# A change to a kernel

A Trainium2 kernel in raw Bass. Each change is traced through the code before it is run; then its result is given, and at the end why.

## The inputs

The reference program's inputs, by name, type and shape:

~~~text
x: float32 [4, 512, 256]
ctx_1024: float32 [4, 512, 256]
fside_BxSxS2_0: float32 [4, 512, 512]
mask_BxS2_ik0: int32 [4, 512]
g_xattn: float32 [2]
g_ffn: float32 [2]
L0_xattn_WQ_w: float32 [256, 256]
L0_xattn_WQ_b: float32 [256]
L0_xattn_WK_w: float32 [256, 256]
L0_xattn_WK_b: float32 [256]
L0_xattn_WV_w: float32 [256, 256]
L0_xattn_WV_b: float32 [256]
L0_xattn_WO_w: float32 [256, 256]
L0_xattn_WO_b: float32 [256]
L0_ffn_w_q: float32 [256, 512]
L0_ffn_w_k: float32 [256, 512]
L0_ffn_w_gate: float32 [256, 64]
L0_ffn_value_experts: float32 [8, 8, 256, 64]
L0_ffn_output_experts: float32 [8, 8, 64, 256]
L1_xattn_ln_gamma: float32 [256]
L1_xattn_ln_beta: float32 [256]
L1_xattn_w_q: float32 [256, 1024]
L1_xattn_w_kv: float32 [256, 2048]
L1_xattn_w_out: float32 [1024, 256]
L1_xattn_b_out: float32 [256]
L1_xattn_gate: float32 [1]
L1_ffn_w_q: float32 [2048, 256]
L1_ffn_keys: float32 [8, 64, 2, 128]
L1_ffn_expert_down: float32 [4096, 256]
L1_ffn_expert_up: float32 [4096, 256]
L1_ffn_norm_w: float32 [256]
~~~

## The kernel

This version passes the check below. Parts that the changes do not touch are left out, as marked.

~~~python
from contextlib import ExitStack
import numpy as np
import concourse.bass as bass
from concourse import mybir
F32 = mybir.dt.float32
BF16 = mybir.dt.bfloat16
I32 = mybir.dt.int32
U32 = mybir.dt.uint32
ALU = mybir.AluOpType
ACT = mybir.ActivationFunctionType
AX = mybir.AxisListType
P = 128
B, S, D = 4, 512, 256
QT = S // P
KC = D // P
# ... lines 16 to 18 left out
class Signal:
    def __init__(self, nc, ctx, name, per):
        self.sem = ctx.enter_context(nc.semaphore(name))
# ... lines 22 to 32 left out
class Attention:
    def __init__(self, heads, dk, group, causal=False):
        self.heads, self.dk, self.group, self.causal = heads, dk, group, causal
# ... lines 36 to 38 left out
        self.groups = heads // group
# ... lines 40 to 44 left out
    def unit(self, u):
        g, r = divmod(u, self.group_units)
        n, j = divmod(r, self.group)
        return g, self.order[n], j, g * self.group + j
    def column(self, u):
        g, qt, j, _ = self.unit(u)
        return g * self.group_units + qt * self.group + j
    def opens_group(self, u):
        return u % self.group_units == self.group - 1
# ... lines 54 to 57 left out
A_ = Attention(16, 16, 4)
B_ = Attention(8, 64, 2, causal=True)
C_ = Attention(16, 64, 2)
EB, HB = 8, 8
HD, NK, TOP = 8, 64, 8
NSEL = HD * TOP
EHI, ELO = 128, 32
def build(nc, a, out):
    with ExitStack() as ctx:
        def sb(name, shape, dt=F32):
            return ctx.enter_context(nc.sbuf_tensor(name, shape, dt))
        def sem(name):
            return ctx.enter_context(nc.semaphore(name))
        banks = ctx.enter_context(nc.psum_tensor("banks", [P, 8, 512], F32))
        bank = [banks[:, i, :] for i in range(8)]
        m = {"out": out, "stored_tiles": 0, "stores": 0}
        m["bank"], m["banks"] = bank, banks
        m["x"] = sb("x", [P, B * QT, D])
        m["ident"] = sb("ident", [P, P])
        m["gates"] = sb("gates", [P, 8])
        m["cols"] = sb("cols", [P, 32])
        m["tick"], m["ticks"] = sb("tick", [P, TICKS]), 0
        m["big1"] = sb("big1", [P, 8192])
        m["big2"] = sb("big2", [P, 8192])
        m["wab"] = sb("wab", [P, 5248])
        m["wc"] = sb("wc", [P, 8192])
        m["work"] = sb("work", [P, 18800])
        s = {n: sem(n) for n in ("x_loaded", "identity_made", "wb_loaded",
# ... lines 86 to 91 stand in the diff
            m[name + ".turned"] = turned
            m[name + ".norm"] = Norm(nc, ctx, m, name, small, second, QT, stage, (turned, KC))
        a_attention(nc, a, m)
# ... lines 95 to 98 left out
def carve(m, key="work"):
    at = [0]
    region = m[key]
    def take(*shape):
        n = int(np.prod(shape))
        v = region[:, at[0]:at[0] + n]
        at[0] += n
        if len(shape) == 2:
            v = v.rearrange("p (a b) -> p a b", b=shape[1])
        elif len(shape) == 3:
            v = v.rearrange("p (a b c) -> p a b c", b=shape[1], c=shape[2])
        return v
    return take
def weight_views(m):
    ta = carve(m, "wab")
    v = {}
    v["A.wq"], v["A.wk"], v["A.wv"] = ta(KC, 256), ta(KC, 256), ta(KC, 256)
    v["A.wo"], v["A.bo"], v["free"] = ta(KC, 256), ta(256), ta(768)
    v["B.gate"], v["B.wq"], v["B.wk"] = ta(KC, HB * EB), ta(KC, 512), ta(KC, 512)
    tc = carve(m, "big1")
    v["C.wq"], v["C.wk"], v["C.wv"] = tc(KC, 1024), tc(KC, 1024), tc(KC, 1024)
    v["C.wo"] = tc(8, 256)
    return v
def fetch_c(eng, a, m):
    s, v = m["s"], weight_views(m)
    eng.dma_start(c_context(m), a["ctxT"].rearrange("(c p) n -> p c n", p=P)).then_inc(s["c_ctx_loaded"], 16)
    for w, key in (("C.wq", "L1_xattn_w_q"), ("C.wk", "C.wk"), ("C.wv", "C.wv"), ("C.wo", "L1_xattn_w_out")):
# ... lines 126 to 132 left out
def fetch_d(eng, a, m):
    s = m["s"]
    wq, keysT, _ = d_views(m)
    eng.dma_start(wq, a["L1_ffn_w_q"].rearrange("(n p) d -> p n d", p=P)).then_inc(s["dq_loaded"], 16)
    eng.dma_start(keysT, a["D.keysT"]).then_inc(s["dq_loaded"], 16)
    m["d_fetched"] = True
def epilogue(nc, out, m):
    tiles = out.rearrange("b (t p) d -> p (b t) d", p=P)
    stored, first = m["s"]["stored"], m["stored_tiles"]
    with nc.Block() as block:
        @block.sync
        def _(eng):
            eng.dma_start(tiles[:, first:, :], m["x"][:, first:, :]).then_inc(stored, 16)
            eng.wait_ge(stored, 16 * (m["stores"] + 1))
class Norm:
    def __init__(self, nc, ctx, m, name, take, second=None, tiles=QT, xstage=None, staged_used=None):
# ... lines 149 to 168 left out
    def on_vector(self, eng, b, part):
# ... lines 170 to 180 left out
        if kind == "add eps" and r == 0:
            eng.wait_ge(self.step.sem, self.step.at(b, base))
            eng.tensor_scalar(self.ve, var, self.eps[0], None, ALU.add).then_inc(self.eps_added.sem, 1)
        if kind == "add eps" and r == 1:
# ... lines 185 to 188 left out
            eng.tensor_scalar(self.ve, self.t2, self.eps[1], None, ALU.add).then_inc(self.eps_added.sem, 1)
        if kind == "root":
# ... lines 191 to 198 left out
            eng.tensor_scalar(self.t1, self.t2, -0.5, 1.5, ALU.mult, ALU.add).then_inc(self.step.sem, 1)
# ... lines 200 to 219 left out
def c_attention(nc, a, m):
    A = C_
    s, v = m["s"], weight_views(m)
    banks, ident, x = m["banks"], m["ident"], m["x"]
    SB = [banks[:, 2 * i:2 * i + 2, :] for i in range(2)]
    TB = [banks[:, 4 + i, :] for i in range(2)]
    FB = [banks[:, 6 + i, :] for i in range(2)]
    wq, wk, wv, wo = (v["C." + w] for w in ("wq", "wk", "wv", "wo"))
    gate = m["gates"][:, 5:6]
    take = carve(m)
    DK, T, PAIR = A.dk, A.tiles, 2
    NS, ON = 4, 12
# ... lines 232 to 234 left out
    xstage, xnT = take(QT, D), [take(KC, S) for _ in range(2)]
    qT, kT = take(2, S), take(2, S)
    prob = take(NS * PAIR, S)
    onorm = take(ON, S)
    y, bo = take(2, D), take(D)
    low, rowsum, rinv = take(NS, PAIR), take(NS, PAIR), take(NS, PAIR)
    CW, HALF = 512, P // 2
    with ExitStack() as ctx:
        def sig(what, per):
            return Signal(nc, ctx, f"C_{what}", per)
        bo_loaded = ctx.enter_context(nc.semaphore("C_bo_loaded"))
# ... lines 246 to 262 left out
        with nc.Block() as block:
            @block.sync
            def _(eng):
# ... lines 266 to 271 left out
            def _(eng):
# ... lines 273 to 425 left out
            def _(eng):
# ... lines 427 to 450 left out
                def take_out(b, t):
# ... lines 452 to 454 left out
                    eng.activation(onorm[:, (b * T + t) % ON, :], FB[0], ACT.Copy).then_inc(on_ready.sem, 1)
# ... lines 456 to 488 left out
            def _(eng):
                def take_x(b, c):
# ... lines 491 to 493 left out
                    eng.tensor_scalar(xnT[b % 2][:, c, :], FB[0] if b == 0 and c == 0 else FB[1], m["cols"][:, 4 + c:5 + c],
                                      m["cols"][:, 6 + c:7 + c], ALU.mult, ALU.add).then_inc(xt_ready.sem, 1)
# ... lines 496 to 500 left out
                def take_queries(b, t):
# ... lines 502 to 504 left out
                    eng.tensor_scalar(qT[:, t % 2, :], FB[1], DK ** -0.5, None, ALU.mult).then_inc(q_ready.sem, 1)
                def lowest(n):
# ... lines 507 to 509 left out
                    eng.tensor_reduce(low[:, n % NS, :], SB[n % 2], AX.X, ALU.max, negate=True).then_inc(low_ready.sem, 1)
# ... lines 511 to 525 left out
                def update(b, qt, bank):
                    eng.wait_ge(out_made.sem, out_made.at(b, qt + 1))
                    eng.tensor_tensor(y[:, qt % 2, :], bank[:, 0:D], bo, ALU.add).then_inc(y_ready.sem, 1)
                    eng.wait_ge(y_ready.sem, y_ready.at(b, qt + 1))
                    xt = x[:, b * QT + qt, :]
                    eng.scalar_tensor_tensor(out=xt, in0=y[:, qt % 2, :], scalar=gate, in1=xt,
                                             op0=ALU.mult, op1=ALU.add).then_inc(turn_done.sem, 1)
# ... lines 533 to 540 left out
                for b, t, u, n in bursts():
# ... lines 542 to 551 left out
                    if u == 1 and b > 0 and 1 <= t <= 4:
                        update(b - 1, t - 1, FB[1])
# ... lines 554 to 562 left out
                for qt in range(QT):
                    update(B - 1, qt, FB[(qt + 1) % 2])
def b_attention(nc, a, m):
    A = B_
    s, v = m["s"], weight_views(m)
    banks, ident, x = m["banks"], m["ident"], m["x"]
    SB, TB = [banks[:, i, :] for i in range(2)], [banks[:, 2 + i, :] for i in range(2)]
    XO, PB, FB = [banks[:, 4 + i, :] for i in range(2)], banks[:, 6, :], banks[:, 7, :]
    VB = SB + TB
    wq, wk, wgate = v["B.wq"], v["B.wk"], v["B.gate"]
    gate = m["gates"][:, 2:3]
    take, wide, spare = carve(m), carve(m, "wc"), carve(m, "wab")
    DK, T, PAIR = A.dk, A.tiles, 2
    HALF = P // 2
    NS, NG = 3, 3
    STEPS, VU, GE = T * QT, QT * HB, A.groups * EB
    w_val = carve(m, "big1")(KC, HB * EB * DK)
    w_out = carve(m, "big2")(HB * EB // 2, D)
    vtok = wide(QT, A.width)
    xstage, xnT = take(QT, D), take(KC, S)
    onT = [wide(T, S), take(T, S)]
# ... lines 584 to 596 stand in the diff
        if b == 0 and n >= UP:
            return (XO + [PB])[(n - UP) % 3]
        return VB[n % 4]
    with ExitStack() as ctx:
        def sig(what, per):
            return Signal(nc, ctx, f"B_{what}", per)
        val_loaded = [ctx.enter_context(nc.semaphore(f"B_val_loaded_{h}")) for h in range(HB)]
        out_loaded = ctx.enter_context(nc.semaphore("B_out_loaded"))
        consts = ctx.enter_context(nc.semaphore("B_consts_made"))
# ... lines 606 to 610 left out
        p_ready, rinv_ready, normed = sig("probs_ready", STEPS), sig("rinv_ready", STEPS), sig("probs_gated", STEPS)
        t_made, pt0_ready, pt1_ready = sig("probs_transposed", STEPS), sig("pT_first_ready", STEPS), sig("pT_second_ready", STEPS)
        av_made, ot_ready = sig("av_made", T), sig("onT_ready", T)
# ... lines 614 to 619 stand in the diff
            for t in range(T):
                for i in range(QT):
                    yield t, i, A.order[i], b * STEPS + t * QT + i
        with nc.Block() as block:
            @block.sync
            def _(eng):
                for h in range(HB):
                    eng.dma_start(w_val[:, :, h * EB * DK:(h + 1) * EB * DK],
                                  a["B.val"].rearrange("(c p) n -> p c n", p=P)[:, :, h * EB * DK:(h + 1) * EB * DK]
# ... lines 629 to 633 left out
            def _(eng):
                eng.memset(cneg, 0.0).then_inc(consts, 1)
                eng.wait_ge(consts, 1)
                eng.affine_select(out=cneg, in_=cneg, compare_op=ALU.is_ge, fill=CAUSAL, base=S - P,
                                  pattern=[[-1, S]], channel_multiplier=1).then_inc(consts, 1)
                eng.iota(rev, pattern=[[-1, EB]], base=EB, channel_multiplier=0,
                         allow_small_or_imprecise_dtypes=True).then_inc(consts, 1)
# ... lines 641 to 646 stand in the diff
            @block.tensor
            def _(eng):
                def turn_x(b, c):
# ... lines 650 to 659 left out
                def gate_logits(b):
                    eng.wait_ge(xt_ready.sem, xt_ready.at(b, KC))
                    for t in range(QT):
                        for kc in range(KC):
                            last = eng.matmul(FB[:, t * 64:(t + 1) * 64], xnT[:, kc, t * P:(t + 1) * P],
                                              wgate[:, kc, :], start=(kc == 0), stop=(kc == KC - 1))
                    last.then_inc(gate_made.sem, 1)
                def keys(b, t):
# ... lines 668 to 675 left out
                    for kc in range(KC):
                        last = eng.matmul(FB, wk[:, kc, t * P:(t + 1) * P], xnT[:, kc, :],
                                          start=(kc == 0), stop=(kc == KC - 1))
                    last.then_inc(k_made.sem, 1)
                def queries(b, t):
# ... lines 681 to 684 left out
                    for kc in range(KC):
                        last = eng.matmul(FB, wq[:, kc, t * P:(t + 1) * P], xnT[:, kc, :],
                                          start=(kc == 0), stop=(kc == KC - 1))
                    last.then_inc(q_made.sem, 1)
                def turn_hits(b):
                    eng.wait_ge(pick.sem, pick.at(b, 6))
                    eng.wait_ge(q_ready.sem, q_ready.at(b, 1))
                    for t in range(QT):
# ... lines 693 to 701 stand in the diff
                            eng.wait_ge(val_scaled.sem, val_scaled.at(b, n - 3))
                        elif n == 0 and b:
                            eng.wait_ge(low_ready.sem, low_ready.at(b - 1, STEPS))
# ... lines 705 to 709 left out
                        for kc in range(KC):
                            last = eng.matmul(value_bank(b, n), xnT[:, kc, t * P:(t + 1) * P],
                                              w_val[:, kc, h * EB * DK:(h + 1) * EB * DK],
                                              start=(kc == 0), stop=(kc == KC - 1))
                        last.then_inc(val_made.sem, 1)
                def scores(b, t, i, qt, n):
# ... lines 716 to 718 left out
                    if t == 0 and i == 0:
                        eng.wait_ge(val_scaled.sem, val_scaled.at(b, UP if b == 0 else VU - 2))
                    else:
                        eng.wait_ge(low_ready.sem, low_ready.at(0, n))
                    for j in range(PAIR):
                        r = slice(j * DK, (j + 1) * DK)
                        last = eng.matmul(SB[j][:, 0:P * (qt + 1)], qT[r, t % 2, qt * P:(qt + 1) * P],
# ... lines 726 to 739 left out
                def weigh(b, t):
# ... lines 741 to 753 left out
                    for kt in range(QT):
                        for j in range(PAIR):
                            h = t * PAIR + j
                            last = eng.matmul(FB[j * DK:(j + 1) * DK, kt * P:], vtok[:, kt, h * DK:(h + 1) * DK],
                                              pT[:, j, kt, kt * P:], start=(kt == 0), stop=(kt == QT - 1))
                    last.then_inc(av_made.sem, 1)
                def choose(b, c):
                    if c == 0:
                        eng.wait_ge(hit_ready.sem, hit_ready.at(b, 1))
                        if b == 0:
                            eng.wait_ge(consts, CONSTS)
# ... lines 765 to 767 left out
                def experts(b, c):
                    if c == 0:
# ... lines 770 to 772 left out
                        for pair in range(QT // 2):
                            eng.matmul(XO[pair], cneg[:, 0:P], cneg, start=True, stop=False)
                    eng.wait_ge(sp_ready.sem, sp_ready.at(b, c + 1))
                    for qt in range(QT):
                        last = eng.matmul(XO[qt // 2][:, qt % 2 * D:(qt % 2 + 1) * D], spread[:, c % NG, qt * P:(qt + 1) * P],
# ... lines 778 to 781 left out
                    turn_x(0, c)
                gate_logits(0)
                values(0, range(0, 1))
                keys(0, 0)
# ... lines 786 to 791 stand in the diff
                    else:
                        choose(b - 1, 0)
                        values(b, range(4, 5))
                        turn_hits(b)
                        values(b, range(5, VU))
                    done = []
                    for t, i, qt, n in steps(b):
# ... lines 799 to 803 left out
                        if b == 0 and UP + c < VU:
                            values(b, range(UP + c, UP + c + 2))
# ... lines 806 to 837 left out
            def _(eng):
                def take_x(b, c):
# ... lines 840 to 843 left out
                    eng.activation(xnT[:, c, :], FB, ACT.Copy).then_inc(xt_ready.sem, 1)
                def squash_gates(b):
# ... lines 846 to 848 left out
                    eng.activation(gates, FB[:, 0:QT * 64].rearrange("p (a e) -> p a e", e=EB), ACT.Sigmoid
# ... lines 850 to 855 left out
                def take_queries(b, t):
                    eng.wait_ge(q_made.sem, q_made.at(b, t + 1))
                    if b or t >= 2:
                        eng.wait_ge(s_made.sem, s_made.at(b, (t - 1) * QT))
                    eng.activation(qT[:, t % 2, :], FB, ACT.Copy, scale=-(DK ** -0.5)).then_inc(q_ready.sem, 1)
# ... lines 861 to 867 stand in the diff
                def spread_probs(qt, n):
                    L = P * (qt + 1)
                    eng.wait_ge(low_ready.sem, low_ready.at(0, n + 1))
# ... lines 871 to 923 left out
            def _(eng):
                def pick_experts(b):
# ... lines 926 to 931 left out
                    eng.tensor_reduce(top, gates, AX.X, ALU.max).then_inc(pick.sem, 1)
# ... lines 933 to 942 left out
                    eng.tensor_tensor(gm, hit, gates, ALU.mult).then_inc(pick.sem, 1)
                    eng.wait_ge(pick.sem, pick.at(b, 6))
                def scale_values(b, n):
                    h, t = VALUES[n]
                    eng.wait_ge(val_made.sem, val_made.at(b, n + 1))
                    if n >= NG:
                        eng.wait_ge(v_ready.sem, v_ready.at(b, n - NG + 1))
# ... lines 950 to 969 left out
                def lowest(qt, n):
# ... lines 971 to 975 left out
                    for j in range(PAIR):
                        last = eng.tensor_tensor_reduce(prob[:, n % NS * PAIR + j, 0:L], SB[j][:, 0:L], cneg[:, S - L:S],
                                                        1.0, 3.0e38, ALU.add, ALU.min, low[:, n % NS, j:j + 1])
# ... lines 979 to 996 left out
                def spread_out(b, c):
                    eng.wait_ge(picked.sem, picked.at(b, c + 1))
                    if c % EB == 0:
                        eng.wait_ge(ot_ready.sem, ot_ready.at(b, c // EB + 1))
                    if c >= NG:
                        eng.wait_ge(sp_used.sem, sp_used.at(b, c - NG + 1))
# ... lines 1003 to 1015 stand in the diff
                        values(b, 0, QT)
                        if b > 1:
                            update(b - 2)
                        spread_out(b - 1, 0)
# ... lines 1020 to 1025 stand in the diff
                            norm.on_vector(eng, b + 1, t * QT + i - 2)
                        if b == B - 1 and 0 <= t * QT + i - 4 < following.parts:
                            if t * QT + i == 4:
                                eng.wait_ge(turn_done.sem, turn_done.at(0, QT))
# ... lines 1030 to 1039 left out
                        if b == 0 and UP + c < VU:
                            values(b, UP + c, UP + c + 2)
# ... lines 1042 to 1048 left out
                    if b == B - 1:
                        update(b - 1)
                for c in range(GE):
                    spread_out(B - 1, c)
                update(B - 1)
def a_attention(nc, a, m):
    A = A_
    s, v = m["s"], weight_views(m)
    banks, ident, x = m["banks"], m["ident"], m["x"]
    SB, TB = [banks[:, j, :] for j in range(4)], banks[:, 4:6, :]
    OB, MB = banks[:, 6, :], banks[:, 7, :]
    wq, wk, wv, wo, bo = (v["A." + w] for w in ("wq", "wk", "wv", "wo", "bo"))
    gate = m["gates"][:, 0:1]
    take, big1, big2, wide = carve(m), carve(m, "big1"), carve(m, "big2"), carve(m, "wc")
    GH, DK, G, STRIP, HALF = A.group, A.dk, A.groups, A.strip, P // 2
    PER = G * QT
# ... lines 1065 to 1080 stand in the diff
    low, rowsum, rinv = take(2, GH), take(2, QT * GH), take(2, QT * GH)
    stats, mv = take(QT, 6), take(QT, 2)
    ve, lnv, rstd, t1, t2 = (take(QT) for _ in range(5))
    shift = take(D)
    scale = DK ** -0.5
    OUT_AT = (5, 6, 10, 12)
    def slot(n):
        b, i = divmod(n, PER)
        more = b + 1 < B
        if i % QT == 3:
            return ("mult", (n - 7) // QT) if n >= 7 and (n - 7) // QT < B * G else None
# ... lines 1092 to 1101 left out
        if more and i in (4, 14):
            return ("v", b + 1, 0 if i == 4 else 1)
        return None
    following = m["B.norm"]
# ... lines 1106 to 1112 stand in the diff
    for on_act in (True, False):
        for n, job in enumerate(job for job in JOBS if (job[0] in ON_ACT) == on_act):
            TOOK[job] = n + 1
    with ExitStack() as ctx:
        def sem(name):
# ... lines 1118 to 1124 stand in the diff
        row_step, fold_step, fold_first = sem("row_step"), sem("fold_step"), sem("fold_first_step")
        ones_made = sem("ones_made")
        job_made, act_took, dve_took = sem("job_made"), sem("act_took"), sem("dve_took")
        strips = [sem(f"strips_loaded_{g}") for g in range(G)]
# ... lines 1129 to 1135 left out
        def bank_free(eng, job):
            sem_, count = took(JOBS[MADE[job] - 2])
            eng.wait_ge(sem_, count)
# ... lines 1139 to 1141 left out
        def fold_rows(eng, b):
# ... lines 1143 to 1153 left out
            eng.tensor_scalar(rows[b % 2][:, 0, :], mm, -1.0, 1.0, ALU.mult, ALU.add).then_inc(row_step, 1)
            eng.tensor_scalar(rows[b % 2][:, 1, :], mm, scale, -scale, ALU.mult, ALU.add).then_inc(row_step, 1)
            eng.tensor_scalar(mcol, mzero, -1.0, 1.0, ALU.mult, ALU.add).then_inc(row_step, 1)
        def fold_bias(eng, b, t, done, n, keep, scratch):
# ... lines 1158 to 1163 left out
            eng.tensor_scalar(keep, rows[b % 2][:, 0, :], mcol[:, t:t + 1], None, ALU.mult).then_inc(done, 1)
# ... lines 1165 to 1167 left out
            eng.tensor_scalar(keep, keep, -MASKED, MASKED, ALU.mult, ALU.add).then_inc(done, 1)
            eng.wait_ge(done, n + 3)
            eng.tensor_tensor(bneg[b % 2][:, t, :], keep, scratch, ALU.subtract).then_inc(done, 1)
        with nc.Block() as block:
            @block.sync
            def _(eng):
                tokens = a["x"].rearrange("b (t p) d -> p (b t) d", p=P)
                context = a["ctxT"].rearrange("(c p) n -> p c n", p=P)
                def load_mask(b):
                    if b:
                        eng.wait_ge(row_step, ROWS * b)
                    eng.dma_start(mraw, a["mask"][b].rearrange("(a k) -> a k", a=1).to_broadcast([P, S])).then_inc(mask_loaded, 16)
# ... lines 1180 to 1193 left out
                def compact(b, g):
                    eng.wait_ge(dve_took, TOOK[("mult", G * b + g)])
                    if b >= 2:
                        eng.wait_ge(job_made, MADE[("out", b - 2, QT - 1)])
                    for j in range(GH):
                        r = (g % 2 * GH + j) * DK
                        eng.dma_start(whole[b % 2][r:r + DK, g // 2, :], onorm[STRIP * j:STRIP * j + DK, g % 2, :]
                                      ).then_inc(compacted[g], 16)
# ... lines 1202 to 1205 left out
                eng.dma_start(wk, a["A.wkT"].rearrange("(c p) n -> p c n", p=P)).then_inc(wk_loaded, 16)
                eng.dma_start(ctxT[:, :, 0:S], context[:, :, 0:S]).then_inc(ctx_first, 16)
                eng.dma_start(wq, a["A.wqT"].rearrange("(c p) n -> p c n", p=P)).then_inc(wq_loaded, 16)
                load_bias(0, 0)
                eng.dma_start(m["cols"][:, 0:14], a["cols"]).then_inc(cols_loaded, 16)
                eng.dma_start(wv, a["A.wvT"].rearrange("(c p) n -> p c n", p=P)).then_inc(wv_loaded, 16)
# ... lines 1212 to 1214 left out
                eng.dma_start(ctxT[:, :, S:], context[:, :, S:]).then_inc(ctx_rest, 16)
                eng.dma_start(wo, a["A.woT"].rearrange("(c p) n -> p c n", p=P)).then_inc(wo_loaded, 16)
                eng.dma_start(bo, a["L0_xattn_WO_b"].rearrange("(a n) -> a n", a=1).to_broadcast([P, D])).then_inc(wo_loaded, 16)
# ... lines 1218 to 1245 left out
            def _(eng):
# ... lines 1247 to 1254 left out
                def shift_x(b):
# ... lines 1256 to 1260 left out
                    for t in range(QT):
                        xt = x[:, b * QT + t, :]
                        eng.tensor_tensor(xt, xt, shift, ALU.add).then_inc(shifted, 1)
# ... lines 1264 to 1267 left out
                for i in range(2):
                    eng.memset(vtok[i][:, :, :, DK:STRIP], 1.0).then_inc(ones_made, 1)
# ... lines 1270 to 1283 left out
            def _(eng):
# ... lines 1285 to 1308 left out
                def queries(b, t, bank):
# ... lines 1310 to 1312 left out
                    for kc in range(KC):
                        last = eng.matmul(bank, wq[:, kc, t * P:(t + 1) * P], xnT[:, kc, :],
                                          start=(kc == 0), stop=(kc == KC - 1))
                    last.then_inc(job_made, 1)
                def keys(b, t, bank):
                    if bank is MB:
                        bank_free(eng, ("k", b, t))
                    if b:
                        eng.wait_ge(ctx_rest, 16)
                    for kc in range(KC):
                        last = eng.matmul(bank, wk[:, kc, t * P:(t + 1) * P], ctxT[:, kc, b * S:(b + 1) * S],
                                          start=(kc == 0), stop=(kc == KC - 1))
                    last.then_inc(job_made, 1)
                def values(b, c, bank):
                    if bank is MB:
                        bank_free(eng, ("v", b, c))
                    else:
                        eng.wait_ge(wv_loaded, 16)
                    for i in range(2):
                        at = b * S + (2 * c + i) * P
                        for kc in range(KC):
                            last = eng.matmul(bank[:, i * D:(i + 1) * D], ctxT[:, kc, at:at + P], wv[:, kc, :],
                                              start=(kc == 0), stop=(kc == KC - 1))
                    last.then_inc(job_made, 1)
                def constant():
                    bank_free(eng, ("const",))
                    eng.wait_ge(cols_loaded, 16)
                    eng.wait_ge(wo_loaded, 32)
                    for kc in range(KC):
                        last = eng.matmul(MB[:, 0:D], m["cols"][:, 12 + kc:13 + kc].to_broadcast([P, P]), wo[:, kc, :],
                                          start=(kc == 0), stop=(kc == KC - 1))
                    last.then_inc(job_made, 1)
                def inverses(g):
                    eng.wait_ge(rinv_ready, g + 1)
                    bank_free(eng, ("mult", g))
                    for qt in range(QT):
                        for j in range(GH):
                            last = eng.matmul(MB[STRIP * j:STRIP * (j + 1), qt * P:(qt + 1) * P],
                                              rinv[:, g % 2, qt * GH + j:qt * GH + j + 1].to_broadcast([P, STRIP]),
# ... lines 1352 to 1359 stand in the diff
                    for kc in range(KC):
                        last = eng.matmul(bank[:, 0:D], whole[b % 2][:, kc, t * P:(t + 1) * P], wo[:, kc, :],
                                          start=(kc == 0), stop=(kc == KC - 1))
                    last.then_inc(job_made, 1)
                def scores(n):
# ... lines 1365 to 1372 left out
                    for j in range(GH):
                        r = slice(STRIP * j, STRIP * j + DK)
                        last = eng.matmul(SB[j], qs[r, g, qt * P:(qt + 1) * P], ks[r, g, :], start=True, stop=True)
# ... lines 1376 to 1390 left out
                def weigh(p, part):
                    b, g = divmod(p // 2, G)
# ... lines 1393 to 1408 left out
                for c in range(KC):
                    turn_x(0, c, SB[1 + c])
# ... lines 1411 to 1415 left out
                queries(0, 0, MB)
                for n in range(LAST + 4):
# ... lines 1418 to 1424 left out
                    if i == 0 and b < B:
                        queries(b, 1, MB)
                    if i == 1 and b < B:
                        keys(b, 1, MB)
                    if i == 2 and b + 1 < B:
                        keys(b + 1, 0, MB)
                    if i == 4 and b + 1 < B:
                        values(b + 1, 0, MB)
                    if n == 5:
                        constant()
                    if i in OUT_AT and 0 < b < B:
                        outputs(b - 1, OUT_AT.index(i), MB)
                    if i in (8, 9) and b + 1 < B:
                        turn_x(b + 1, i - 8, MB)
                    if i == 13 and b + 1 < B:
                        queries(b + 1, 0, MB)
                    if i == 14 and b + 1 < B:
                        values(b + 1, 1, MB)
                    if 1 <= n <= LAST:
# ... lines 1444 to 1451 stand in the diff
                    eng.wait_ge(stat_step, (2 * QT + 1) * (b + 1))
                    eng.activation(lnv, ve, ACT.Ln).then_inc(root_step, 1)
                    eng.wait_ge(root_step, 2 * b + 1)
# ... lines 1455 to 1457 left out
                def take_x(b, c, bank):
                    eng.wait_ge(job_made, MADE[("x", b, c)])
                    eng.activation(xnT[:, c, :], bank, ACT.Copy).then_inc(act_took, 1)
                def take_values(b, c, bank):
# ... lines 1462 to 1464 left out
                    eng.activation(vtok[b % 2][:, 2 * c:2 * c + 2, :, 0:DK],
                                   bank.rearrange("p (t h r) -> p t h r", t=2, r=DK), ACT.Copy).then_inc(act_took, 1)
# ... lines 1467 to 1480 left out
                def take_o(g):
# ... lines 1482 to 1484 left out
                    eng.activation(oT, OB, ACT.Copy).then_inc(o_taken, 1)
                eng.wait_ge(s["scalars_loaded"], 16)
                eng.activation(m["gates"][:, 0:5], m["gates"][:, 0:5], ACT.Tanh).then_inc(s["scalars_ready"], 1)
# ... lines 1488 to 1511 left out
            def _(eng):
# ... lines 1513 to 1516 left out
                def add_eps(b):
# ... lines 1518 to 1520 left out
                    eng.tensor_scalar(ve, mv[:, :, 1], EPS, None, ALU.add).then_inc(stat_step, 1)
                def refine(b):
# ... lines 1523 to 1527 left out
                    eng.tensor_scalar(t1, t2, -0.5, 1.5, ALU.mult, ALU.add).then_inc(newton_step, 1)
                    eng.wait_ge(newton_step, 4 * b + 3)
                    eng.tensor_tensor(rstd, rstd, t1, ALU.mult).then_inc(newton_step, 1)
                def take_first(job, out, bank, col, row):
                    eng.wait_ge(job_made, MADE[job])
                    eng.scalar_tensor_tensor(out=out, in0=bank, scalar=m["cols"][:, col:col + 1], in1=rows[0][:, row, :],
                                             op0=ALU.add, op1=ALU.mult).then_inc(dve_took, 1)
                def take_queries(b, t, bank):
# ... lines 1536 to 1540 left out
                    eng.scalar_tensor_tensor(out=qc[:, t, :], in0=bank, scalar=m["cols"][:, t:t + 1], in1=rows[b % 2][:, 1, :],
                                             op0=ALU.add, op1=ALU.mult).then_inc(dve_took, 1)
                def take_keys(b, t, bank):
# ... lines 1544 to 1548 left out
                    eng.scalar_tensor_tensor(out=kc_[:, t, :], in0=bank, scalar=m["cols"][:, 2 + t:3 + t], in1=rows[b % 2][:, 0, :],
                                             op0=ALU.add, op1=ALU.mult).then_inc(dve_took, 1)
                def lowest(n, j):
# ... lines 1552 to 1561 left out
                    eng.tensor_tensor_reduce(prob[:, n % 2, j, :], SB[j], bneg[b % 2][:, qt, :], 1.0, 3.0e38,
                                             ALU.add, ALU.min, low[:, n % 2, j:j + 1]).then_inc(low_ready, 1)
# ... lines 1564 to 1568 left out
                def normalise(g):
                    eng.wait_ge(job_made, MADE[("mult", g)])
                    eng.wait_ge(o_taken, g + 1)
                    if g >= 2:
                        eng.wait_ge(compacted[(g - 2) % G], 16 * GH * ((g - 2) // G + 1))
                    eng.tensor_tensor(onorm[:, g % 2, :], MB, oT, ALU.mult).then_inc(dve_took, 1)
# ... lines 1575 to 1581 left out
                def add_constant():
                    eng.wait_ge(job_made, MADE[("const",)])
                    eng.wait_ge(wo_loaded, 32)
                    eng.tensor_tensor(shift, MB[:, 0:D], bo, ALU.add).then_inc(dve_took, 1)
                    eng.wait_ge(dve_took, TOOK[("const",)])
                    eng.tensor_scalar(shift, shift, gate, None, ALU.mult).then_inc(shift_step, 2)
                def update(b, t, bank):
                    eng.wait_ge(job_made, MADE[("out", b, t)])
                    eng.wait_ge(shifted, QT * b + t + 1)
                    xt = x[:, b * QT + t, :]
                    eng.scalar_tensor_tensor(out=xt, in0=bank[:, 0:D], scalar=gate, in1=xt, op0=ALU.mult, op1=ALU.add
                                             ).then_inc(dve_took, 1)
# ... lines 1594 to 1603 left out
                eng.tensor_tensor(m["gates"][:, 5:6], m["gates"][:, 1:2], m["gates"][:, 4:5], ALU.mult
                                  ).then_inc(s["scalars_ready"], 1)
# ... lines 1606 to 1610 left out
                for n in range(LAST + 4):
# ... lines 1612 to 1616 left out
                    if n == LAST:
                        invert(B * G - 1)
                    if 1 <= n <= LAST:
                        take_pair(n - 1)
                    if n == 0:
                        take_keys(0, 0, OB)
                        take_queries(0, 0, MB)
                    if i % QT == 3 and n >= 7:
                        normalise((n - 7) // QT)
                    if i == 0 and b < B:
                        take_queries(b, 1, MB)
                    if i == 1 and b < B:
                        take_keys(b, 1, MB)
                    if i == 2 and b + 1 < B:
                        take_keys(b + 1, 0, MB)
                    if n == 5:
                        add_constant()
                    if i in OUT_AT and 0 < b < B:
                        update(b - 1, OUT_AT.index(i), MB)
                    if i == 13 and b + 1 < B:
                        take_queries(b + 1, 0, MB)
# ... lines 1638 to 1644 left out
                        refine(b + 1)
                    if n >= LAST - 3 and n - LAST + 3 < following.parts:
                        if n == LAST - 3:
# ... lines 1648 to 1655 stand in the diff
    HP, WP, UPP, XP = bank[0:2], bank[2:5], bank[5:7], bank[7]
    NT, NJ = B * QT, 4
    NB, BP = 8, 8
# ... lines 1659 to 1662 left out
    take, wide, spare = carve(m), carve(m, "wc"), carve(m, "wab")
    down = carve(m, "big1")(KC * ELO, EHI)
# ... lines 1665 to 1667 left out
    lot = [wide(3 * NF * CP // 2).bitcast(BF16).rearrange("p (n f j) -> p n f j", f=3, n=CP) for _ in range(2)]
# ... lines 1669 to 1671 left out
    xstage, xnT = take(D), [take(KC, P) for _ in range(2)]
    sims = take(2 * HD, NK)
    Hg = [take(ELO, P) for _ in range(2)]
    G = [spare(ELO, P), take(ELO, P)]
# ... lines 1676 to 1682 left out
    paf, pbf = (take(NSEL).bitcast(BF16).rearrange("p (n two) -> p n two", two=2) for _ in range(2))
    i1, i2, over = take(NSEL), take(NSEL), take(NSEL)
    iota, odd = take(TOP // 2).bitcast(BF16).rearrange("p (a two) -> p a two", two=2), take(1)
    gate = m["gates"][:, 3:4]
    every_other = ident.rearrange("p (n two) -> p two n", two=2)
    SELECT, PICK = 3, 5
    with ExitStack() as ctx:
        def sig(what, per):
            return Signal(nc, ctx, f"D_{what}", per)
        def sem(what):
            return ctx.enter_context(nc.semaphore("D_" + what))
        down_loaded = sem("down_loaded")
        fold_made, fold_ready, consts, odd_ready = sem("fold_made"), sem("fold_ready"), sem("consts"), sem("odd_ready")
# ... lines 1696 to 1708 left out
        with nc.Block() as block:
            @block.sync
            def _(eng):
                if "d_fetched" not in m:
                    fetch_d(eng, a, m)
                eng.dma_start(down, a["D.downT"]).then_inc(down_loaded, 16)
                eng.dma_start(up, a["D.up"]).then_inc(s["up_loaded"], 16)
# ... lines 1716 to 1722 left out
            def _(eng):
                eng.iota(iota.rearrange("p a two -> p (a two)"), pattern=[[1, TOP]], base=0, channel_multiplier=0,
                         allow_small_or_imprecise_dtypes=True).then_inc(consts, 1)
                eng.iota(iota_hi, pattern=[[1, EHI]], base=0, channel_multiplier=0,
                         allow_small_or_imprecise_dtypes=True).then_inc(consts, 1)
                eng.iota(iota_lo, pattern=[[1, NF]], base=0, channel_multiplier=0,
                         allow_small_or_imprecise_dtypes=True).then_inc(consts, 1)
            @block.tensor
            def _(eng):
# ... lines 1732 to 1833 left out
            def _(eng):
# ... lines 1835 to 1890 left out
            def _(eng):
                eng.wait_ge(consts, 3)
                eng.wait_ge(s["x_first_loaded"], 16)
                eng.wait_ge(s["x_loaded"], 16)
                eng.tensor_reduce(odd, every_other[:, 1, :], AX.X, ALU.add).then_inc(odd_ready, 1)
# ... lines 1896 to 2007 left out
                def update(i, par):
                    eng.wait_ge(up_made.sem, up_made.at(i, 1))
                    xt = x[:, i, :]
                    eng.scalar_tensor_tensor(out=xt, in0=UPP[par][:, 0:D], scalar=gate, in1=xt, op0=ALU.mult, op1=ALU.add
                                             ).then_inc(turn_done.sem, 1)
# ... lines 2013 to 2075 left out
~~~

## The check

Each version is built for the chip and then run in the instruction-level simulator with its race detector on. The run must end, and the outputs must be finite and agree with the reference within bounds. A version can fail by a data race, a semaphore race, a deadlock, NaN or inf, wrong values, a read of memory that it has not written, or a refusal by the build. The simulator fills memory that was never written with NaN and refuses most reads of bytes that still belong to an earlier tile. The race detector takes semaphore waits and drains, with what follows from them, as order. Queue order serves between TensorE's matmuls and transposes, except in the row-tile case below; on another engine it does not order a compute instruction's write after an earlier compute instruction's read, whatever the distance. It also counts as data races, when nothing orders them, two engines on one PSUM bank and 32-partition quadrant, reads included; two matmuls from different row tiles of one tiling mode into one bank and quadrant; and two Pool instructions in which different Q7 cores both read or both write the same 16 partitions, the cores being counted from each operand's start partition. A wait on an engine's compute instruction covers its earlier compute instructions. Most reads of SBUF or PSUM bytes last written under another tensor's name are refused, padding included.

## Change 1, to the kernel above

~~~diff
--- before.py
+++ after.py
@@ -86,6 +86,9 @@
                                  "wc_loaded", "c_ctx_loaded", "stored", "dq_loaded", "up_loaded", "x_first_loaded", "scalars_loaded", "scalars_ready")}
         m["s"] = s
         m["stats"] = sb("stats", [P, 128])
+        m["A.compacted"] = [sem(f"A_compacted_{g}") for g in range(A_.groups)]
+        m["A.onorm"] = m["work"][:, 16752:17776].rearrange("p (a b) -> p a b", b=S)
+        m["A.last_whole"] = m["work"][:, 17776:18800].rearrange("p (a b) -> p a b", b=S)
         small, stage = carve(m, "stats"), carve(m)(QT, D)
         for name, heads, second in (("B", B_, None), ("C", C_, EPS)):
             turned = Signal(nc, ctx, name + "_xn_transposed", KC)
@@ -584,13 +587,15 @@
     pickers = spare(GE, P // 2).bitcast(BF16)
     qT, kT = take(2, S), spare(2, S)
     prob, pT = take(NS * PAIR, S), take(PAIR, QT, S)
-    scaled, spread = take(NG, EB * DK), take(NG, S)
+    scaled = take(NG, EB * DK)
     low, rowsum, rinv = take(NS, PAIR), take(NS, PAIR), take(NS, PAIR)
     gates, hit, gm = (take(QT * HB, EB) for _ in range(3))
     top_gate = take(2, QT * HB)
     hitT = [take(S // 2).bitcast(BF16) for _ in range(2)]
     best, rev = take(QT * HB), take(EB)
     cneg = take(S)
+    spread = take(NG, S)
+    late_whole, late_w, late_gate = m["A.last_whole"], v["A.wo"], m["gates"][:, 0:1]
     VALUES = [(h, t) for h in range(HB) for t in range(QT)]
     UP = 2 * QT
     def value_bank(b, n):
@@ -614,6 +619,8 @@
         hit_turned, hit_ready = sig("hit_turned", 1), sig("hitT_ready", 1)
         picked, sp_ready, sp_used = sig("picked_made", GE), sig("spread_ready", GE), sig("spread_used", GE)
         turn_done = sig("x_updated", QT)
+        late_made = ctx.enter_context(nc.semaphore("B_first_attention_made"))
+        late_added = ctx.enter_context(nc.semaphore("B_first_attention_added"))
         norm, following = m["B.norm"], m["C.norm"]
         CONSTS = 5 + A.groups
         def steps(b):
@@ -641,6 +648,8 @@
                 for i in range(2):
                     eng.memset(hitT[i], 0.0).then_inc(consts, 1)
                 for g in range(A.groups):
+                    if g == A.groups - 1:
+                        eng.wait_ge(late_made, QT)
                     eng.tensor_copy(pickers[:, g * EB:(g + 1) * EB, :].rearrange("p e (j k) -> p e j k", j=2),
                                     ident[:, g * 2 * EB:(g + 1) * 2 * EB].rearrange("p (j e) -> p e j", j=2)
                                     .unsqueeze(3).to_broadcast([P, EB, 2, DK])).then_inc(consts, 1)
@@ -693,9 +702,19 @@
                         last = eng.transpose(FB[0:HB * EB, t * P:(t + 1) * P],
                                              hit[:, t * HB:(t + 1) * HB, :].rearrange("p h e -> p (h e)"), ident[:, :])
                     last.then_inc(hit_turned.sem, 1)
+                def late_outputs():
+                    for g in range(A_.groups):
+                        eng.wait_ge(m["A.compacted"][g], 16 * A_.group * B)
+                    for t in range(QT):
+                        for kc in range(KC):
+                            last = eng.matmul(XO[t // 2][:, t % 2 * D:(t % 2 + 1) * D], late_whole[:, kc, t * P:(t + 1) * P],
+                                              late_w[:, kc, :], start=(kc == 0), stop=(kc == KC - 1))
+                        last.then_inc(late_made, 1)
                 def values(b, units):
                     for n in units:
                         h, t = VALUES[n]
+                        if b == 0 and n in (UP, UP + 1):
+                            eng.wait_ge(late_added, 2 * (n - UP) + 2)
                         if b == 0 and n >= UP + 3:
                             eng.wait_ge(val_scaled.sem, val_scaled.at(b, n - 2))
                         elif n >= 4 and (b or n < UP):
@@ -786,6 +805,7 @@
                 values(0, range(1, 2))
                 queries(0, 0)
                 values(0, range(2, UP))
+                late_outputs()
                 for b in range(B):
                     if b == 0:
                         turn_hits(b)
@@ -861,7 +881,7 @@
                 def take_hits(b):
                     eng.wait_ge(hit_turned.sem, hit_turned.at(b, 1))
                     if b < 2:
-                        eng.wait_ge(consts, CONSTS)
+                        eng.wait_ge(consts, 5)
                     if b >= 2:
                         eng.wait_ge(picked.sem, picked.at(b - 2, GE))
                     eng.activation(hitT[b % 2][0:HB * EB, :], FB[0:HB * EB, :], ACT.Copy).then_inc(hit_ready.sem, 1)
@@ -1003,13 +1023,19 @@
                     elif b:
                         eng.wait_ge(sp_used.sem, sp_used.at(b - 1, GE))
                     eng.tensor_tensor(spread[:, c % NG, :], PB, onT[b % 2][:, c // EB, :], ALU.mult).then_inc(sp_ready.sem, 1)
+                def late_update():
+                    for t in range(QT):
+                        eng.wait_ge(late_made, t + 1)
+                        xt = x[:, (B - 1) * QT + t, :]
+                        eng.scalar_tensor_tensor(out=xt, in0=XO[t // 2][:, t % 2 * D:(t % 2 + 1) * D], scalar=late_gate,
+                                                 in1=xt, op0=ALU.mult, op1=ALU.add).then_inc(late_added, 1)
                 def update(b):
                     eng.wait_ge(sp_used.sem, sp_used.at(b, GE))
                     for qt in range(QT):
                         xt = x[:, b * QT + qt, :]
                         eng.scalar_tensor_tensor(out=xt, in0=XO[qt // 2][:, qt % 2 * D:(qt % 2 + 1) * D], scalar=gate,
                                                  in1=xt, op0=ALU.mult, op1=ALU.add).then_inc(turn_done.sem, 1)
-                eng.wait_ge(consts, CONSTS)
+                eng.wait_ge(consts, 3)
                 pick_experts(0)
                 for b in range(B):
                     if b:
@@ -1020,6 +1046,7 @@
                         values(b, QT, VU)
                     else:
                         values(b, 0, UP)
+                        late_update()
                     done = []
                     for t, i, qt, n in steps(b):
                         if b < B - 1 and 0 <= t * QT + i - 2 < norm.parts:
@@ -1065,16 +1092,16 @@
     LAST = B * PER
     ctxT, braw = big2(KC, B * S), big2(QT, S)
     vtok = [big1(QT, A.heads, STRIP) for _ in range(2)]
-    onorm, whole = big1(2, S), [big1(KC, S) for _ in range(2)]
+    onorm, whole = m["A.onorm"], [big1(KC, S), m["A.last_whole"]]
     pT = [wide(GH, QT, 2 * P) for _ in range(2)]
     xstage = take(QT, D)
     prob = take(2, GH, S)
     qs, ks = take(G, S), take(G, S)
     qc, kc_ = take(2, S), take(2, S)
-    oT = take(S)
-    rows = [take(2, S) for _ in range(2)]
+    oT = big1(S)
+    rows = [big1(2, S), take(2, S)]
     mm, bt = take(S), take(S)
-    xnT = take(KC, S)
+    xnT = big1(KC, S)
     bneg = [big2(QT, S), take(QT, S)]
     mraw, mcraw = big1(S).bitcast(I32), take(QT).bitcast(I32)
     mcol, mzero = take(QT), take(QT)
@@ -1106,7 +1133,6 @@
     JOBS = [("kg",), ("x", 0, 0), ("x", 0, 1), ("qg",), ("v", 0, 0), ("v", 0, 1), ("k", 0, 0), ("q", 0, 0)]
     for n in range(LAST + 4):
         JOBS += [slot(n)] if slot(n) is not None else []
-    JOBS += [("out", B - 1, t) for t in range(QT)]
     MADE = {job: n + 1 for n, job in enumerate(JOBS)}
     ON_ACT = ("x", "v")
     TOOK = {}
@@ -1118,7 +1144,7 @@
             return ctx.enter_context(nc.semaphore("A_" + name))
         cols_loaded, wk_loaded, wq_loaded, wv_loaded = sem("cols_loaded"), sem("wk_loaded"), sem("wq_loaded"), sem("wv_loaded")
         wo_loaded, shift_step, shifted = sem("wo_loaded"), sem("shift_step"), sem("x_shifted")
-        compacted = [sem(f"compacted_{g}") for g in range(G)]
+        compacted = m["A.compacted"]
         ctx_first, ctx_rest = sem("ctx_first_loaded"), sem("ctx_rest_loaded")
         mask_loaded, bias_loaded = sem("mask_loaded"), [sem(f"bias_loaded_{t}") for t in range(QT)]
         stat_step, root_step, newton_step, staged = sem("stat_step"), sem("root_step"), sem("newton_step"), sem("xn_staged")
@@ -1352,8 +1378,7 @@
                                               ident[:, :], start=True, stop=True)
                     last.then_inc(job_made, 1)
                 def outputs(b, t, bank):
-                    if bank is MB:
-                        bank_free(eng, ("out", b, t))
+                    bank_free(eng, ("out", b, t))
                     if t == 0:
                         for g in range(G):
                             eng.wait_ge(compacted[g], 16 * GH * (b + 1))
@@ -1444,8 +1469,6 @@
                         turn_probs(n - 1, 1)
                     if n >= 3 and (n - 3) // 2 < LAST // 2:
                         weigh((n - 3) // 2, (n - 3) % 2)
-                for t in range(QT):
-                    outputs(B - 1, t, SB[t])
             @block.scalar
             def _(eng):
                 def root(b):
@@ -1648,8 +1671,7 @@
                             eng.wait_ge(dve_took, TOOK[("out", 0, QT - 1)])
                             eng.wait_ge(job_made, MADE[("x", B - 1, 1)])
                         following.on_vector(eng, 0, n - LAST + 3)
-                for t in range(QT):
-                    update(B - 1, t, SB[t])
+                eng.wait_ge(shifted, QT * B)
 def product_key_experts(nc, a, m):
     s = m["s"]
     bank, ident, x = m["bank"], m["ident"], m["x"]
~~~

### Trace

**Step 1. The hunks.**
- Line 86: allocates four `A_compacted_g` semaphores outside the stages. `A.onorm` is work columns 16752 to 17776, `A.last_whole` is 17776 to 18800.
- Line 584: `spread` moves to the end of B's work carve. `late_whole`, `late_w` (`A.wo`) and `late_gate` are named.
- Line 614: semaphores `late_made` and `late_added`.
- Line 641: Pool waits `late_made` >= 4 before the last pickers copy.
- Lines 693 and 786: TensorE `late_outputs` into `XO` (banks 4 and 5); `values` for n = 8 and 9 waits on `late_added`.
- Line 861: `take_hits` waits `consts` 5 instead of 9.
- Lines 1003 and 1020: VectorE `late_update`; its opening wait drops to `consts` 3.
- Line 1065: A's buffers move between work and big1.
- Lines 1106, 1118, 1352, 1444, 1648: the four last-batch output jobs leave A, and VectorE ends on `shifted`.

**Step 2. Does A's space hold?** In big1, with STRIP = 32, the two vtok take 2048 each. Then come whole[0] 1024, oT 512, rows[0] 1024, xnT 1024 and mraw 512. The sum is 8192, exactly the tensor. In work the carve adds 1024 + 4096 + 4096 + 2048 + 1024 (rows[1]) + 1024 + 2048 + 4 + 8 + 72 + 32 + 20 + 256 = 15752, below 16752. The views are disjoint.

**Step 3. Does B tread on the late data?** B's work carve runs xstage and xnT 2048, onT[1] 2048, qT 1024, prob 3072, pT 4096, scaled 1536, low and its pair 18, gates to gm 768, top_gate 64, hitT 512, best and rev 40, cneg 512: 15738. Then `spread` takes 1536 and ends at 17274. `last_whole` starts at 17776 and is clear. The tail of `spread` lies on `A.onorm`, which the last compaction DMAs read. The first `spread_out` is in b = 1, after VectorE waited on `late_made` 4. TensorE reached that only after `eng.wait_ge(m["A.compacted"][g], 16 * A_.group * B)`: 16 · 4 · 4 = 256, which is four DMAs of 16 for each of four batches. The overwrite follows the reads. All these views belong to the tensor `work`, so no name changes.

**Step 4. Is `A.wo` still there?** It occupies wab columns 1536 to 2048. Pickers occupy 32 · 64 = 2048 columns from 0, and group 3 begins at 24 · 64 = 1536, exactly on wo. `if g == A.groups - 1: eng.wait_ge(late_made, QT)` holds that copy until the fourth output is done. kT begins at 2048 and does not touch it.

**Step 5. Do the changed `consts` waits deadlock or admit a stale read?** The increments are memset 1, affine_select 2, rev 3, hitT 4 and 5, pickers 6 to 9. VectorE needs cneg and rev in the printed lines, so 3 fits; `take_hits` writes hitT, so 5 fits. TensorE's `choose` still waits for 9, after `late_outputs`. Pool waits on TensorE; TensorE before that point needs values 0 to 7 and the early keys and queries, for which VectorE now needs only `consts` 3. Had VectorE kept 9, values 4 to 7 could have hung on it. No cycle shows.

**Step 6. `late_outputs` against `late_update`, by hand.** TensorE runs:
- t = 0: two matmuls into `XO[0][:, 0:256]`, bank 4, all 128 partitions; `late_made` = 1.
- t = 1: two matmuls into `XO[0][:, 256:512]`, again bank 4; `late_made` = 2.
- t = 2 and 3: bank 5; `late_made` = 3, then 4.

Between t = 0 and t = 1 there is no wait in the loop. VectorE runs `eng.wait_ge(late_made, t + 1)`: at t = 0 it needs 1, and then reads `in0=XO[0][:, 0:256]` from bank 4.

Could that read coincide with TensorE's t = 1 write to bank 4? VectorE's preceding work is `values(b, 0, UP)`, whose waits concern `val_made` up to 8, all before `late_outputs`. TensorE takes no wait on `late_added` until n = 8, after all four outputs. So neither direction is ordered: the read needs only count 1, and the second group needs nothing from VectorE. Disjoint columns do not help, because the Trainium skill's PSUM page makes the hazard bank × quadrant, a VectorE read against a TensorE write included. The same holds at t = 2: VectorE reads bank 5 after count 3 while TensorE writes t = 3 into bank 5.

**Step 7. Are the accumulation bits harmed?** The `start=True` at t = 1 clears bank 4's bits, but group t = 0 has finished its sum and data stays. Values are not affected by that.

**Step 8. Remaining places.** `values` n = 8 waits `late_added` 2 and writes XO[0]; n = 9 waits 4 and writes XO[1]. Those are whole-bank counts and protect the overwrite. The updated x of batch 3 is first normalised by VectorE in b = 2; `val_made` for n = 9 follows `late_added` 4, so VectorE's wait on it in `scale_values` covers the writes. The x shift is covered by `eng.wait_ge(shifted, QT * B)`. `compact` looks up `out` only for batches 0 and 1, so the removed jobs are not missed. In `outputs`, all remaining calls use MB and slots, so the unconditional `bank_free` changes nothing.

**Step 9. Weighing.** Space, lifetimes, wo, constants and deadlock close. The bank 4 and bank 5 pairs stay open: VectorE waits per output while two outputs share a bank. Semaphore order is missing on every schedule, so the race detector should report a PSUM conflict between the t = 1 matmul and the t = 0 update. The forecast is a data race.

Verdict before the run: it fails with a data race (chance of passing: 5 in 100).

### Result

The version failed with a data race.

~~~text
PsumBankConflict: PSUM bank conflict (core 0): DVE READ(banks) and the earlier PE WRITE(banks) both use PSUM bank 4, partitions 0-31, and nothing orders them: the earlier instruction is PE instruction #3250 and engine DVE is only synchronized with PE instructions through #3248.
Prior Instruction I-6324 :  PE Matmult out=[dt.float32@banks_set+2304:[[4096, 128], [1, 256]]] in=[dt.float32@wab_set+1792:[[5248, 128], [1, 256]], dt.float32@work_set+18416:[[18800, 128], [1, 128]]] start_tensor_calc=False stop_tensor_calc=True tile_size=(128, 128) tile_position=(0, 0)  update:S[B_first_attention_made]++1
Current Instruction I-9722 : DVE TensorScalarPtr wait:S[B_first_attention_made]>=1 out=[dt.float32@x_set+3072:[[4096, 128], [1, 256]]] in=[dt.float32@banks_set+2048:[[4096, 128], [1, 256]], dt.float32@gates_set:[[8, 128], [1, 1]], dt.float32@x_set+3072:[[4096, 128], [1, 256]]] op0=AluOpType.mult reverse0=False op1=AluOpType.add reverse1=False apply_transpose=False is_tensor_scalar_addr=False is_scalar_tensor_tensor=True is_tensor_tensor_scan=False negate_second_output=False  update:S[B_first_attention_added]++1
~~~

## Trying a fix

Step 6 found this fault: DVE I-9722 reads banks+2048 after B_first_attention_made>=1, synchronized through PE #3248, while PE #3250 writes banks+2304, also bank 4. Each wait must count both outputs of its bank, 2 then 4; the shared wait line mends bank 5 too.

~~~diff
--- before.py
+++ after.py
@@ -1026,5 +1026,5 @@
                 def late_update():
                     for t in range(QT):
-                        eng.wait_ge(late_made, t + 1)
+                        eng.wait_ge(late_made, t // 2 * 2 + 2)
                         xt = x[:, (B - 1) * QT + t, :]
                         eng.scalar_tensor_tensor(out=xt, in0=XO[t // 2][:, t % 2 * D:(t % 2 + 1) * D], scalar=late_gate,
~~~

The waits become 2, 2, 4, 4, so every read of bank 4 or 5 follows both groups in that bank. TensorE needs nothing from late_added before all four outputs are issued, so the higher counts close no cycle. Later writes at n = 8 and 9 already wait for 2 and 4. What remains is a fault hidden behind this one, likely around the lowered consts waits or the moved buffers, whose users are partly left out. Chance of passing: 87 in 100.

The patched version passed the check.

The patched version passed, so the bank 5 pair is closed with the bank 4 pair. It was not run on a chip. The patch cures the fault: the first update of each bank can no longer run beside that bank's second output, and that meeting was the fault itself. The printed `late_outputs` is another place where the order could be made, by a wait on `late_added` before the second output of each bank; that was not tried. The forecast's doubt about the `consts` waits and moved buffers, partly a guess at left-out lines, brought no failure.

## Why change 1 failed

The rule, from the Trainium skill's PSUM page, goes by bank and quadrant, so disjoint columns do not help. Before the change, `outputs(B - 1, t, SB[t])` gave each late output a bank of its own, so a count per output sufficed. By the same page a chip would be harmed: such a meeting raises `PSUM_COLLISION`, and the read mostly returns wrong data.

The trace in hindsight. The forecast was right, and step 6 decided it: "the read needs only count 1". One clause of step 5 is false: it says that VectorE needs `rev` "in the printed lines", but no printed VectorE line reads `rev`, and most of `pick_experts` is left out. The forecast does not rest on it. The bank 5 pair of step 6 is the same fault by the code, though the message does not name it. Step 2's exact total of 8192 rests on STRIP = 32, whose definition is left out. The patched version keeps the layout, the `consts` waits of 3 and 5 and the held pickers copy, so the simulator accepts what steps 2 to 5 and 8 closed.

To carry over. When matmul outputs are packed several to a PSUM bank and another engine drains them by a counting semaphore, check that each drain is ordered against every other output into the same bank and quadrant. For an output issued after the one being drained, either the drain waits for that output, or that output waits for the drain; a wait for the drain's own columns alone does not order the two.
